# Reordering the first-block preparation of the down-projection weight forms: part loads, form computation and DRAM stores in the up-projection loop

A Trainium2 kernel in Tile, reviewed for correctness before it was run.

## The reference

~~~python
import numpy as np
import jax
import jax.numpy as jnp
def _softmax(x, axis=-1):
    return jax.nn.softmax(x, axis=axis)
def _gelu(x):
    return jax.nn.gelu(x, approximate=True)
def _silu(x):
    return jax.nn.silu(x)
def _sigmoid(x):
    return jax.nn.sigmoid(x)
def _layernorm(x, axis=-1, eps=1e-05):
    m = jnp.mean(x, axis=axis, keepdims=True)
    v = jnp.var(x, axis=axis, keepdims=True)
    return (x - m) / jnp.sqrt(v + eps)
def _scatter_add(tgt, idx, src, axis=0):
    return tgt.at[idx].add(src)
def _segment_sum(src, seg, n):
    return jax.ops.segment_sum(src, seg, n)
kernel_name = 'mk_prb_d1_jaxref_r4_c24616'
def setup_inputs(seed: int=0):
    np.random.seed(seed)
    _w = jnp.asarray
    def _L0_attn_setup():
        import jax, jax.numpy as jnp
        import numpy as np
        from functools import partial
        B, T, C = (4, 512, 512)
        H = C
        LAYER_IDX, TOTAL_LAYERS = (12, 24)
        def wkv_v4(k, v, w, u):
            w_eff = -jnp.exp(w)
            kT = jnp.swapaxes(k, 0, 1)
            vT = jnp.swapaxes(v, 0, 1)
            Bn, Hn = (k.shape[0], k.shape[2])
            aa = jnp.zeros((Bn, Hn), k.dtype)
            bb = jnp.zeros((Bn, Hn), k.dtype)
            pp = jnp.full((Bn, Hn), -1e+38, k.dtype)
            def step(carry, kv_t):
                aa, bb, pp = carry
                kt, vt = kv_t
                ww = u + kt
                p = jnp.maximum(pp, ww)
                e1 = jnp.exp(pp - p)
                e2 = jnp.exp(ww - p)
                y = (e1 * aa + e2 * vt) / (e1 * bb + e2)
                ww2 = w_eff + pp
                p2 = jnp.maximum(ww2, kt)
                e1b = jnp.exp(ww2 - p2)
                e2b = jnp.exp(kt - p2)
                return ((e1b * aa + e2b * vt, e1b * bb + e2b, p2), y)
            _, yT = jax.lax.scan(step, (aa, bb, pp), (kT, vT))
            return jnp.swapaxes(yT, 0, 1)
        key = jax.random.key(seed)
        ks = jax.random.split(key, 8)
        x = jax.random.normal(ks[0], (B, T, C), dtype=jnp.float32)
        li, tl = (float(LAYER_IDX), float(TOTAL_LAYERS))
        ar_c = jnp.arange(C, dtype=jnp.float32)
        mu_k = (ar_c / C) ** (1.0 - li / tl)
        mu_r = mu_k / 2.0
        mu_v = mu_k + 0.3 * li / (tl - 1.0)
        ar_h = jnp.arange(H, dtype=jnp.float32)
        wkv_w = -5.0 + 8.0 * (ar_h / (H - 1)) ** (0.7 + 1.3 * li / (tl - 1.0))
        wkv_u = 0.5 * ((jnp.arange(1, H + 1) % 3).astype(jnp.float32) - 1.0) + jnp.log(0.3)
        s = 1.0 / np.sqrt(C)
        Wr = jax.random.normal(ks[1], (H, C), jnp.float32) * s
        Wk = jax.random.normal(ks[2], (H, C), jnp.float32) * s
        Wv = jax.random.normal(ks[3], (H, C), jnp.float32) * s
        Wo = jax.random.normal(ks[4], (C, H), jnp.float32) * s
        return {'x': x, 'mu_r': mu_r, 'mu_k': mu_k, 'mu_v': mu_v, 'wkv_w': wkv_w, 'wkv_u': wkv_u, 'Wr': Wr, 'Wk': Wk, 'Wv': Wv, 'Wo': Wo}
    _L0_attn_in = _L0_attn_setup()
    def _L0_ffn_setup():
        import jax, jax.numpy as jnp
        import numpy as np
        B, S, D, H = (4, 512, 512, 2048)
        def fwht(x):
            orig_shape = x.shape
            n = orig_shape[-1]
            x = x.reshape(-1, n)
            h = 1
            while h < n:
                xb = x.reshape(-1, n // (2 * h), 2, h)
                a = xb[:, :, 0, :]
                b = xb[:, :, 1, :]
                x = jnp.stack([a + b, a - b], axis=2).reshape(-1, n)
                h *= 2
            scale = jnp.asarray(1.0 / np.sqrt(n), dtype=x.dtype)
            return (x * scale).reshape(orig_shape)
        key = jax.random.key(seed)
        kx, k1, k2, k3 = jax.random.split(key, 4)
        x = jax.random.normal(kx, (B, S, D), dtype=jnp.float32)
        W1 = jax.random.normal(k1, (H, D), dtype=jnp.float32) * (1.0 / np.sqrt(D))
        W2 = jax.random.normal(k2, (D, H), dtype=jnp.float32) * (1.0 / np.sqrt(H))
        W3 = jax.random.normal(k3, (H, D), dtype=jnp.float32) * (1.0 / np.sqrt(D))
        return {'x': x, 'W1': W1, 'W2': W2, 'W3': W3}
    _L0_ffn_in = _L0_ffn_setup()
    _d = {'L0_attn_x': _L0_attn_in['x'], 'L0_attn_mu_r': _L0_attn_in['mu_r'], 'L0_attn_mu_k': _L0_attn_in['mu_k'], 'L0_attn_mu_v': _L0_attn_in['mu_v'], 'L0_attn_wkv_w': _L0_attn_in['wkv_w'], 'L0_attn_wkv_u': _L0_attn_in['wkv_u'], 'L0_attn_Wr': _L0_attn_in['Wr'], 'L0_attn_Wk': _L0_attn_in['Wk'], 'L0_attn_Wv': _L0_attn_in['Wv'], 'L0_attn_Wo': _L0_attn_in['Wo'], 'L0_ffn_W1': _L0_ffn_in['W1'], 'L0_ffn_W2': _L0_ffn_in['W2'], 'L0_ffn_W3': _L0_ffn_in['W3']}
    _x0 = _d['L0_attn_x']
    _d['L0_attn_x'] = jax.random.normal(jax.random.fold_in(jax.random.key(seed), 1), (4, 2048, 512), dtype=_x0.dtype)
    del _x0
    return _d
def reference(L0_attn_x, L0_attn_mu_r, L0_attn_mu_k, L0_attn_mu_v, L0_attn_wkv_w, L0_attn_wkv_u, L0_attn_Wr, L0_attn_Wk, L0_attn_Wv, L0_attn_Wo, L0_ffn_W1, L0_ffn_W2, L0_ffn_W3):
    def _L0_attn_ref(x, mu_r, mu_k, mu_v, wkv_w, wkv_u, Wr, Wk, Wv, Wo):
        import jax, jax.numpy as jnp
        import numpy as np
        from functools import partial
        B, T, C = (4, 512, 512)
        H = C
        LAYER_IDX, TOTAL_LAYERS = (12, 24)
        def wkv_v4(k, v, w, u):
            w_eff = -jnp.exp(w)
            kT = jnp.swapaxes(k, 0, 1)
            vT = jnp.swapaxes(v, 0, 1)
            Bn, Hn = (k.shape[0], k.shape[2])
            aa = jnp.zeros((Bn, Hn), k.dtype)
            bb = jnp.zeros((Bn, Hn), k.dtype)
            pp = jnp.full((Bn, Hn), -1e+38, k.dtype)
            def step(carry, kv_t):
                aa, bb, pp = carry
                kt, vt = kv_t
                ww = u + kt
                p = jnp.maximum(pp, ww)
                e1 = jnp.exp(pp - p)
                e2 = jnp.exp(ww - p)
                y = (e1 * aa + e2 * vt) / (e1 * bb + e2)
                ww2 = w_eff + pp
                p2 = jnp.maximum(ww2, kt)
                e1b = jnp.exp(ww2 - p2)
                e2b = jnp.exp(kt - p2)
                return ((e1b * aa + e2b * vt, e1b * bb + e2b, p2), y)
            _, yT = jax.lax.scan(step, (aa, bb, pp), (kT, vT))
            return jnp.swapaxes(yT, 0, 1)
        shifted = jnp.pad(x, ((0, 0), (1, 0), (0, 0)))[:, :-1]
        xr = mu_r * x + (1.0 - mu_r) * shifted
        xk = mu_k * x + (1.0 - mu_k) * shifted
        xv = mu_v * x + (1.0 - mu_v) * shifted
        r = jnp.einsum('btc,hc->bth', xr, Wr)
        k = jnp.einsum('btc,hc->bth', xk, Wk)
        v = jnp.einsum('btc,hc->bth', xv, Wv)
        wkv = wkv_v4(k, v, wkv_w, wkv_u)
        return jnp.einsum('bth,ch->btc', jax.nn.sigmoid(r) * wkv, Wo)
    def _L0_ffn_ref(x, W1, W2, W3):
        import jax, jax.numpy as jnp
        import numpy as np
        B, S, D, H = (4, 512, 512, 2048)
        def fwht(x):
            orig_shape = x.shape
            n = orig_shape[-1]
            x = x.reshape(-1, n)
            h = 1
            while h < n:
                xb = x.reshape(-1, n // (2 * h), 2, h)
                a = xb[:, :, 0, :]
                b = xb[:, :, 1, :]
                x = jnp.stack([a + b, a - b], axis=2).reshape(-1, n)
                h *= 2
            scale = jnp.asarray(1.0 / np.sqrt(n), dtype=x.dtype)
            return (x * scale).reshape(orig_shape)
        up_gate = jnp.einsum('bsd,hd->bsh', x, W1)
        up_lin = jnp.einsum('bsd,hd->bsh', x, W3)
        hidden = jax.nn.silu(up_gate) * up_lin
        hidden = fwht(hidden)
        out = jnp.einsum('bsh,dh->bsd', hidden, W2)
        return out
    x = L0_attn_x
    xn = _layernorm(x, axis=-1)
    x = x + _L0_attn_ref(xn, L0_attn_mu_r, L0_attn_mu_k, L0_attn_mu_v, L0_attn_wkv_w, L0_attn_wkv_u, L0_attn_Wr, L0_attn_Wk, L0_attn_Wv, L0_attn_Wo) + _L0_ffn_ref(xn, L0_ffn_W1, L0_ffn_W2, L0_ffn_W3)
    return x
_drawn_inputs = setup_inputs
def setup_inputs(seed=0):
    import zlib
    import numpy as np
    out = dict(_drawn_inputs(seed))
    spreads = {}
    factors = {'L0_attn_mu_r': 3.509, 'L0_attn_wkv_u': 64.0}
    for name, (base, spread) in spreads.items():
        noise = np.random.default_rng([zlib.crc32(name.encode()), seed]).standard_normal(out[name].shape)
        drawn = base * np.exp(spread * noise) if base else spread * noise
        out[name] = jnp.asarray(drawn.astype(out[name].dtype))
    for name, factor in factors.items():
        out[name] = (out[name] * factor).astype(out[name].dtype)
    return out
~~~

## The kernel before

This version passed the check below.

~~~python
from contextlib import ExitStack
import concourse.bass as bass
import concourse.tile as tile
from concourse import mybir
from concourse.bass import ds, ts
from concourse._compat import with_exitstack
F32 = mybir.dt.float32
AF = mybir.ActivationFunctionType
ALU = mybir.AluOpType
PSUM = bass.MemoryType.PSUM
DRAM = bass.MemoryType.DRAM
P = 128
H = 512
TB = 2 * H
TP = TB // P
OFF = 4
EPS = 1e-5
PP0 = -1e38
class InOrder:
    def __init__(self, tc, engine):
        self.tc, self.engine = tc, engine
    def __getattr__(self, op):
        issue = getattr(self.engine, op)
        def ordered(*args, **kwargs):
            return self.tc.keep_in_program_order(issue(*args, **kwargs))
        return ordered
@with_exitstack
def tile_rwkv_attn_hadamard_ffn(
    ctx: ExitStack,
    tc: tile.TileContext,
    x: bass.AP,
    xT: bass.AP,
    vecs: bass.AP,
    wrkv: bass.AP,
    wpart: bass.AP,
    w2: bass.AP,
    wo: bass.AP,
    had: bass.AP,
    eye: bass.AP,
    outT: bass.AP,
    n_batch: int,
):
    nc = tc.nc
    NT, C = x.shape
    F = 2 * w2.shape[1] * P
    NB = C // P
    KH = NB // 2
    NF = F // P
    NR = (NF + NB) // 2
    QR = NR // 2
    n_blocks = NT // TB
    per_batch = n_blocks // n_batch
    pe, dve, act, pool, sp = (InOrder(tc, e) for e in (nc.tensor, nc.vector, nc.scalar, nc.gpsimd, nc.sync))
    const = ctx.enter_context(tc.tile_pool(name="const", bufs=1))
    ring_a = ctx.enter_context(tc.tile_pool(name="ring_a", bufs=3))
    small = ctx.enter_context(tc.tile_pool(name="small", bufs=2))
    ps = ctx.enter_context(tc.tile_pool(name="ps", bufs=1, space=PSUM))
    dram = ctx.enter_context(tc.tile_pool(name="dram", bufs=1, space=DRAM))
    part_w = dram.tile([3 * KH + NF, P, 7, KH, P], F32, name="part_w")
    down_w = dram.tile([2, 7, KH, P, QR, P], F32, name="down_w")
    deep_w = dram.tile([3, 7, P, QR, P], F32, name="deep_w")
    stat_d = dram.tile([n_blocks, 2, TB], F32, name="stat_d")
    right = const.tile([P, 2, NR, TB], F32, name="right")
    xnT = const.tile([P, NB, OFF + TB], F32, name="xnT")
    tf = const.tile([P, 4, KH, H], F32, name="tf")
    k_sb, v_sb = (const.tile([P, NB, TB], F32, name=n) for n in ("k_sb", "v_sb"))
    pieces_w = const.tile([P, 8, QR, P], F32, name="pieces_w")
    sa, sb = (const.tile([P, OFF + TB], F32, name=n) for n in ("sa", "sb"))
    e1b, e1 = (const.tile([P, TB], F32, name=n) for n in ("e1b", "e1"))
    banks = [ps.tile([P, H], F32, name=f"bank{b}") for b in range(8)]
    turn = [0]
    NP = NF // 2
    def unit(j):
        return right[:, j // NP, j % NP, :]
    def r_of(h):
        return right[:, h // KH, NP + h % KH, :]
    def row_of(kind, h):
        return r_of(h) if kind == 0 else (k_sb, v_sb)[kind - 1][:, h, :]
    def half_ring(n, *shape):
        flat = pieces_w[:, 4 * (n % 2) : 4 * (n % 2) + 4].rearrange("p u q c -> p (u q c)")
        size = 1
        for d in shape:
            size *= d
        names = [f"d{a}" for a in range(len(shape))]
        return flat[:, 0:size].rearrange(f"p ({' '.join(names)}) -> p {' '.join(names)}", **dict(zip(names, shape)))
    def bank():
        turn[0] += 1
        return banks[(turn[0] - 1) % 8]
    x_tok = k_sb.rearrange("p b t -> p (b t)").rearrange("p (t c) -> p t c", c=C)
    spread = v_sb[:, 0:2, :]
    stage = [v_sb[:, 2 + s // 2, ts(s % 2, H)] for s in range(4)]
    u2_of = [e1b[:, ts(g, H)] for g in range(KH)]
    x22_of = [e1[:, ts(g, H)] for g in range(KH)]
    mix_of = {1: tf.rearrange("p f k t -> p (f k t)").rearrange("p (b t) -> p b t", t=TB)}
    mix_of[2], mix_of[0] = right[:, 0, 0:NB, :], right[:, 0, NB : 2 * NB, :]
    t4_of = {kind: unit(NP + n) for n, kind in enumerate((1, 2, 0))}
    vec = const.tile([P, 5, NB], F32, name="vec")
    omm = const.tile([P, 3, NB], F32, name="omm")
    weff = const.tile([P, NB], F32, name="weff")
    had_sb, eye_sb, ones = (const.tile([P, P], F32, name=n) for n in ("had_sb", "eye_sb", "ones"))
    neg_half = const.tile([P, TP], F32, name="neg_half")
    carry = const.tile([P, NB, 3], F32, name="carry")
    def load_tokens(i):
        sp.dma_start(out=x_tok, in_=x[ds(i * TB, TB), :].rearrange("(p t) c -> p t c", p=P))
    def load_channels(i, t0=0, n=TB):
        dst = xnT[:, :, OFF + t0 : OFF + t0 + n]
        sp.dma_start(out=dst, in_=xT[:, ds(i * TB + t0, n)].rearrange("(b p) t -> p b t", p=P))
    def token_statistics(key, tok):
        m = tok.shape[1]
        st = small.tile([P, TP, nc.vector.BN_STATS_DIM], F32, tag="st", name=f"st_{key}")
        mv = small.tile([P, TP, nc.vector.BN_AGGR_DIM], F32, tag="mv", name=f"mv_{key}")
        rs = small.tile([P, 2, TP], F32, tag="rs", name=f"rs_{key}")
        for t in range(m):
            dve.bn_stats(out=st[:, t, :], in_=tok[:, t, :])
        for t in range(m):
            dve.bn_aggr(out=mv[:, t, :], in_=st[:, t, :])
        dve.tensor_scalar(rs[:, 0, 0:m], mv[:, 0:m, 1], EPS, None, ALU.add)
        pool.tensor_tensor(rs[:, 0, 0:m], rs[:, 0, 0:m], neg_half[:, 0:m], ALU.pow)
        dve.scalar_tensor_tensor(rs[:, 1, 0:m], mv[:, 0:m, 0], -1.0, rs[:, 0, 0:m], ALU.mult, ALU.mult)
        return rs
    def statistics(i):
        rs = token_statistics(i, x_tok)
        sp.dma_start(out=stat_d[i].rearrange("s (p t) -> p s t", p=P), in_=rs)
        sp.dma_start(out=spread, in_=stat_d[i].unsqueeze(0).to_broadcast([P, 2, TB]))
    def token_before(i):
        if i % per_batch == 0:
            dve.memset(xnT[:, :, OFF - 1 : OFF], 0.0)
        else:
            dve.tensor_copy(xnT[:, :, OFF - 1 : OFF], xnT[:, :, OFF + TB - 1 : OFF + TB])
    def normalize():
        for b in range(NB):
            for s, op in ((0, ALU.mult), (1, ALU.add)):
                xb = xnT[:, b, OFF : OFF + TB]
                dve.tensor_tensor(xb, xb, spread[:, s, :], op)
                yield
    HT = H // P
    def load_first_tokens(t, m):
        src = x[ds(t * P, m * P), :].rearrange("(t p) c -> p t c", p=P)
        sp.dma_start(out=x_tok[:, t : t + m, :], in_=src)
    def first_statistics(half):
        return token_statistics(f"f{half}", x_tok[:, half * HT : (half + 1) * HT, :])
    def first_diagonals(half, rs):
        diag = v_sb[:, half, :].rearrange("p (s t q) -> p s t q", s=2, q=P)
        for t in range(HT):
            dve.tensor_scalar(diag[:, 0, t], eye_sb, rs[:, 0, t : t + 1], None, ALU.mult)
            act.activation(diag[:, 1, t], eye_sb, AF.Copy, scale=rs[:, 1, t : t + 1])
        return diag
    def first_spread(diag):
        pts = []
        for s in range(2):
            pts.append(bank())
            pe.matmul(pts[s], lhsT=ones, rhs=diag[:, s].rearrange("p t q -> p (t q)"), start=True, stop=True)
        return pts
    def first_normalized(half, pts):
        for b in range(NB + 1):
            if b < NB:
                xb = xnT[:, b, OFF + half * H : OFF + (half + 1) * H]
                dve.tensor_tensor(xb, xb, pts[0], ALU.mult)
                dve.tensor_tensor(xb, xb, pts[1], ALU.add)
                mix_before(1, b, half * H, H)
            if b:
                mix_here(1, b - 1, half * H, H)
    def mix_before(kind, b, t0=0, n=TB):
        m, before = mix_of[kind][:, b, t0 : t0 + n], xnT[:, b, OFF - 1 + t0 : OFF - 1 + t0 + n]
        act.activation(m, before, AF.Copy, scale=omm[:, kind, b : b + 1])
    def mix_here(kind, b, t0=0, n=TB):
        m, here = mix_of[kind][:, b, t0 : t0 + n], xnT[:, b, OFF + t0 : OFF + t0 + n]
        dve.scalar_tensor_tensor(m, here, vec[:, kind, b : b + 1], m, ALU.mult, ALU.add)
    def mixed_block(kind, b):
        mix_before(kind, b)
        mix_here(kind, b)
    def mixed(kind):
        for b in range(NB):
            mixed_block(kind, b)
    def load_square(i, kind):
        t = half_ring({1: 0, 2: 1, 0: 0}[kind], NB, C)
        sp.dma_start(out=t, in_=wrkv[kind])
        return t
    def projected(kind, w, h, half):
        pt = bank()
        for b in range(NB):
            pe.matmul(
                pt, lhsT=w[:, b, ts(h, P)], rhs=mix_of[kind][:, b, ts(half, H)], start=(b == 0), stop=(b == NB - 1)
            )
        dst = row_of(kind, h)[:, ts(half, H)]
        if kind == 0:
            act.activation(dst, pt, AF.Tanh, scale=0.5)
        else:
            act.copy(dst, pt)
    def wkv(h):
        w_h, u_h = weff[:, h : h + 1], vec[:, 4, h : h + 1]
        r, k, v = (row_of(kind, h) for kind in range(3))
        a0, a1, b0, b1 = sa[:, OFF - 1 : OFF - 1 + TB], sa[:, OFF : OFF + TB], sb[:, OFF - 1 : OFF - 1 + TB], sb[:, OFF : OFF + TB]
        first_a, first_b, last_a, last_b = a0[:, 0:1], b0[:, 0:1], a1[:, TB - 1 : TB], b1[:, TB - 1 : TB]
        tt, stt, scan, copy = dve.tensor_tensor, dve.scalar_tensor_tensor, dve.tensor_tensor_scan, dve.tensor_copy
        cy = [carry[:, h, n : n + 1] for n in range(3)]
        def exp(t):
            act.activation(t, t, AF.Exp)
        copy(first_a, cy[0])
        scan(a1, w_h.to_broadcast([P, TB]), k, first_a, ALU.add, ALU.max)
        tt(b1, k, a1, ALU.subtract)
        yield
        stt(e1b, a0, w_h, a1, ALU.add, ALU.subtract)
        stt(e1, k, u_h, a0, ALU.add, ALU.max)
        stt(k, k, u_h, e1, ALU.add, ALU.subtract)
        tt(e1, a0, e1, ALU.subtract)
        copy(cy[0], last_a)
        yield
        exp(b1)
        exp(e1b)
        yield
        copy(first_a, cy[1])
        tt(a1, b1, v, ALU.mult)
        scan(a1, e1b, a1, first_a, ALU.mult, ALU.add)
        copy(cy[1], last_a)
        yield
        exp(k)
        exp(e1)
        yield
        copy(first_b, cy[2])
        scan(b1, e1b, b1, first_b, ALU.mult, ALU.add)
        copy(cy[2], last_b)
        tt(v, k, v, ALU.mult)
        yield
        num, den = e1, e1b
        tt(den, e1, b0, ALU.mult)
        tt(den, den, k, ALU.add)
        dve.reciprocal(den[:, 0:H], den[:, 0:H])
        yield
        dve.reciprocal(den[:, H:TB], den[:, H:TB])
        yield
        tt(num, e1, a0, ALU.mult)
        tt(num, num, v, ALU.add)
        stt(r, r, 1.0, num, ALU.add, ALU.mult)
        stt(r, r, 0.5, den, ALU.mult, ALU.mult)
        yield
    def quarters(m, first):
        return [m[:, kh * KH : (kh + 1) * KH, first + t * H : first + (t + 1) * H] for kh in range(2) for t in range(2)]
    def by_tile(t):
        return t.rearrange("p (k t) -> p k t", t=H)
    b11, b12, b21, b22 = quarters(xnT, OFF)
    t1, t2, t3, t4 = (tf[:, n] for n in range(4))
    def token_forms():
        sub = ALU.subtract
        pool.tensor_tensor(t1, b12, b11, sub)
        pool.tensor_tensor(t2, b22, t1, sub)
        pool.tensor_tensor(t3, b22, b12, sub)
        pool.tensor_tensor(t4, b21, t2, sub)
    def mix_forms(kind):
        m11, m12, m21, m22 = quarters(mix_of[kind], 0)
        if kind == 1:
            f1, f2 = (by_tile(s[:, OFF : OFF + TB]) for s in (sa, sb))
        else:
            slot = half_ring({2: 1, 0: 0}[kind], 2, KH, H)
            f1, f2 = slot[:, 0], slot[:, 1]
        f4 = by_tile(t4_of[kind])
        right_of[kind] = (m11, m21, m22, f1, f2, m12, f4)
        for out, x, y in ((f1, m12, m11), (f2, m22, f1), (m12, m22, m12), (f4, m21, f2)):
            dve.tensor_tensor(out, x, y, ALU.subtract)
            yield
    right_of = {"up": (b11, b21, b22, t1, t2, t3, t4)}
    def seven(key, w, right, tail, on11, on22, on12):
        m11, m21, m22, f1, f2, f3, f4 = right
        def product(pt, form, right, start):
            for b in range(KH):
                pe.matmul(
                    pt, lhsT=w[:, form, b, :], rhs=right[:, b, :], start=start and b == 0, stop=b == KH - 1,
                    skip_group_check=True,
                )
        s5 = small.tile([P, H], F32, tag="s5", name=f"s5_{key}")
        pa, pf, pb, pc, pd = (bank() for _ in range(5))
        product(pa, 0, m11, True)
        act.copy(pb, pa)
        product(pf, 4, f1, True)
        act.copy(s5, pf)
        product(pb, 5, f2, False)
        act.copy(pc, pb)
        for f in tail:
            f()
        product(pa, 1, m21, False)
        on11(pa)
        product(pb, 3, f3, False)
        act.copy(pd, pb)
        on22(pa, pb, s5)
        product(pc, 6, m22, False)
        on12(pc, s5)
        product(pd, 2, f4, False)
        return pb, pc, pd
    def seven_forms(t, a11, a12, a22, a21):
        sub = ALU.subtract
        pool.tensor_tensor(t[1], a21, a22, ALU.add)
        pool.tensor_tensor(t[2], t[1], a11, sub)
        pool.tensor_tensor(t[3], a12, t[2], sub)
        pool.tensor_tensor(t[0], a11, a21, sub)
    def forms_in(t):
        seven_forms([t[:, n] for n in range(3, 7)], *(t[:, n] for n in range(4)))
    def load_parts(i, n):
        t = ring_a.tile([P, 7, KH, P], F32, tag="a", name=f"part_{i}_{n}")
        if is_first(i, n):
            sp.dma_start(out=t[:, 0:4], in_=wpart[n])
            forms_in(t)
        else:
            sp.dma_start(out=t, in_=part_w[n])
        return t
    def is_first(i, n):
        return i == (1 if n < 3 * KH else 0)
    def keep_parts(i, n, t):
        if is_first(i, n):
            sp.dma_start(out=part_w[n], in_=t)
    def projected_pair(i, n, w, tail, hook):
        keep_parts(i, n, w)
        kind, g = (1, 2, 0)[n // KH], n % KH
        d11, d12, d21, d22 = (row_of(kind, mh * KH + g)[:, ts(t, H)] for mh in range(2) for t in range(2))
        def out(d, p):
            if kind == 0:
                act.activation(d, p, AF.Tanh, scale=0.5)
            else:
                act.copy(d, p)
        def on11(pa):
            out(d11, pa)
            hook()
        def on22(pa, pb, s5):
            dve.tensor_tensor(d22, pb, s5, ALU.add)
            hook()
        def on12(pc, s5):
            dve.tensor_tensor(d12, pc, s5, ALU.add)
            hook()
        pb, pc, pd = seven(f"{i}_r{n}", w, right_of[kind], tail, on11, on22, on12)
        left = [lambda: out(d21, pd)]
        if kind == 0:
            left += [lambda: out(d22, d22), lambda: out(d12, d12)]
        return left
    def up(i, j, w, tail, step):
        keep_parts(i, 3 * KH + j, w)
        h0, h1 = unit(j)[:, 0:H], unit(j)[:, H:TB]
        def on11(pa):
            act.activation(h0, pa, AF.Tanh, scale=0.5)
        def on22(pa, pb, s5):
            dve.scalar_tensor_tensor(h0, h0, 1.0, pa, ALU.add, ALU.mult)
            step()
            dve.tensor_tensor(pb, pb, s5, ALU.add)
        def on12(pc, s5):
            dve.tensor_tensor(pc, pc, s5, ALU.add)
            step()
        pb, pc, pd = seven(f"{i}_{j}", w, right_of["up"], tail, on11, on22, on12)
        return (
            lambda: act.activation(h1, pc, AF.Tanh, scale=0.5),
            lambda: dve.tensor_tensor(h0, h0, pd, ALU.mult),
            lambda: dve.scalar_tensor_tensor(h1, h1, 1.0, pc, ALU.add, ALU.mult),
            lambda: dve.tensor_tensor(h1, h1, pb, ALU.mult),
        )
    fold = [unit(NP + n) for n in range(NP)]
    def fold_load(n, m):
        for a in range(n, m):
            sp.dma_start(out=fold[a].rearrange("p (k c) -> p k c", c=C), in_=w2[:, a])
    def fold_products(n, m):
        left = []
        for part in (fold[a][:, ts(k, C)] for a in range(n, m) for k in range(2)):
            pt = bank()
            pe.matmul(pt, lhsT=had_sb, rhs=part, start=True, stop=True)
            left.append((part, pt))
        return left
    def fold_evict(left):
        for part, pt in left:
            act.mul(part, pt, 0.5 / float(F) ** 0.5)
    def fold_butterflies():
        at, spare = list(fold), e1
        s = 1
        while s < NP:
            for a in range(NP):
                if a & s:
                    continue
                xa, xb = at[a], at[a | s]
                dve.tensor_tensor(spare, xa, xb, ALU.subtract)
                dve.tensor_tensor(xa, xa, xb, ALU.add)
                at[a | s], spare = spare, xb
            s *= 2
        for a in range(NP):
            x0, x1 = at[a][:, 0:C], at[a][:, C : 2 * C]
            dve.tensor_tensor(spare[:, 0:C], x0, x1, ALU.add)
            dve.tensor_tensor(spare[:, C : 2 * C], x0, x1, ALU.subtract)
            at[a], spare = spare, at[a]
        return sorted(enumerate(at), key=lambda p: p[1] is not e1)
    def down_parts(n):
        t = half_ring(n, 7, KH, P)
        if n >= NP:
            sp.dma_start(out=t[:, 0:4], in_=wo[n - NP])
        return t
    def down_forms(j, at, t):
        n, a = at[j] if j < NP else (j, None)
        def keep(form, src):
            far = down_w[n // QR, form : form + src.shape[1], :, :, n % QR, :]
            sp.dma_start(out=far.rearrange("f g p c -> p (f g) c"), in_=src.rearrange("p f g c -> p (f g) c"))
        if n < NP:
            a = a.rearrange("p (k m g c) -> p k m g c", k=2, m=2, c=P)
            seven_forms([t[:, f] for f in range(4)], a[:, 0, 0], a[:, 1, 0], a[:, 1, 1], a[:, 0, 1])
            for form, src in ((0, a[:, 0, 0:1]), (1, a[:, 1]), (3, t[:, 0:4])):
                keep(form, src)
        else:
            forms_in(t)
            keep(0, t)
    PARTS = ((0, 0), (1, 0), (1, 1), (0, 1))
    DEEP = (1, 4, 6)
    def deep_forms(m):
        t = pieces_w[:, 0:7]
        for n, (rh, g) in enumerate(PARTS):
            sp.dma_start(out=t[:, n], in_=down_w[rh, DEEP[m], g])
        forms_in(t)
        return t
    def keep_deep(m, t):
        sp.dma_start(out=deep_w[m].rearrange("f p q c -> p f q c"), in_=t)
    def plain(form):
        return [("plain", form, PARTS[n]) for n in (0, 1, 3, 2)]
    def deep(m, *which):
        return [("deep", m, n) for n in which]
    order = (0, 1, 4, 6, 5, 3, 2)
    whole_program = [p for form in order for p in plain(form)]
    p1 = plain(0)
    program = [p1[0], p1[1], *deep(0, 0, 1), p1[2], *deep(0, 2), p1[3], *deep(0, 3, 4, 5), *deep(1, 0), *deep(0, 6)]
    for m, n in ((1, 1), (2, 0), (1, 2), (2, 1), (1, 3), (1, 4), (2, 2), (1, 5), (2, 3), (2, 4), (2, 5), (1, 6), (2, 6)):
        program += deep(m, n)
    program += plain(5) + plain(3) + plain(2)
    DEEP_AT = (0, 4, 5, 6, 1, 3, 2)
    def piece(i, u):
        return pieces_w[:, (u + 4 - len(program if i else whole_program)) % 8]
    def load_piece(i, u):
        pieces = program if i else whole_program
        if u < len(pieces):
            kind, form, n = pieces[u]
            src = down_w[n[0], form, n[1]] if kind == "plain" else deep_w[form, DEEP_AT[n]]
            sp.dma_start(out=piece(i, u), in_=src)
    whole, lo, hi = slice(0, H), slice(0, H // 2), slice(H // 2, H)
    x11, x12, x22 = stage[0:2], stage[2:4], x22_of
    x21 = x11
    def quarter(kh, half, rh, cols):
        return right[:, kh, rh * QR : (rh + 1) * QR, ds(half * H + cols.start, cols.stop - cols.start)]
    def parts_of(kh, half):
        return [quarter(kh, half, rh, cols) for rh in range(2) for cols in (lo, hi)]
    def difference(out, x0, x1):
        dve.tensor_tensor(out, x0, x1, ALU.subtract)
    def differences(out, x0, x1):
        for o, p0, p1 in zip(out, x0, x1):
            difference(o, p0, p1)
    def add(slot, pt, cols=whole):
        dve.tensor_tensor(slot[:, cols], pt[:, cols], slot[:, cols], ALU.add)
    class Down:
        def __init__(self, i):
            self.i, self.u = i, 0
        def at(self, mh, g, half):
            return ts(mh * KH + g, P), ds(self.i * TB + half * H, H)
        def residual(self, slots, mh, half):
            for g in range(KH):
                c, t = self.at(mh, g, half)
                sp.dma_start(out=slots[g], in_=xT[c, t])
        def store(self, slot, mh, g, half, cols=whole):
            c, t = self.at(mh, g, half)
            sp.dma_start(out=outT[c, t][:, cols], in_=slot[:, cols])
        def product(self, pt, rows, cols, start=False):
            load_piece(self.i, self.u + 7)
            self.u += 1
            self.matmuls(pt, self.u - 1, rows, cols, start)
        def matmuls(self, pt, u, rows, cols, start=False):
            w = piece(self.i, u)
            for n in range(QR):
                pe.matmul(
                    pt[:, cols], lhsT=w[:, n, :], rhs=rows[:, n, :], start=start and n == 0, stop=n == QR - 1,
                    skip_group_check=True,
                )
        def plain_product(self, pts, y, then, start=False):
            for g in range(KH):
                for rh in range(2):
                    self.product(pts[g], quarter(*y, rh, whole), whole, start and rh == 0)
                then(g)
    def down_whole(i, advance, next_parts):
        d = Down(i)
        y11, y12, y21, y22 = (parts_of(kh, half) for kh in range(2) for half in range(2))
        pa, pb, pc = ([bank() for _ in range(KH)] for _ in range(3))
        s5 = [small.tile([P, H], F32, tag="s5", name=f"s5_{i}_d{g}") for g in range(KH)]
        d.residual(x11, 0, 0)
        d.plain_product(pa, (0, 0), lambda g: act.copy(pb[g], pa[g]), True)
        differences(y11, y12, y11)
        advance(1)
        next_parts()
        def c11(g):
            add(x11[g], pa[g])
            d.store(x11[g], 0, g, 0)
        d.plain_product(pa, (1, 0), c11)
        d.residual(x12, 0, 1)
        d.residual(x22, 1, 1)
        advance(8)
        d.plain_product(pc, (0, 0), lambda g: act.copy(s5[g], pc[g]), True)
        differences(y12, y22, y12)
        for g in range(KH):
            add(x22[g], s5[g])
        advance(4)
        d.plain_product(pc, (1, 1), lambda g: None)
        differences(y22, y22, y11)
        d.plain_product(pb, (1, 1), lambda g: act.copy(u2_of[g], pb[g]))
        differences(y21, y21, y22)
        for g in range(KH):
            add(x12[g], pc[g])
            add(x12[g], u2_of[g])
            d.store(x12[g], 0, g, 1)
        d.residual(x21, 1, 0)
        advance(3)
        def c22(g):
            add(x22[g], pb[g])
            d.store(x22[g], 1, g, 1)
        d.plain_product(pb, (0, 1), c22)
        advance(7)
        def c21(g):
            add(x21[g], pb[g])
            d.store(x21[g], 1, g, 0)
        d.plain_product(pb, (1, 0), c21)
    class Deep:
        def __init__(self, down, m, banks_of, rights, slots):
            self.down, (self.a, self.b, self.f), self.q, self.t = down, banks_of, rights, slots
            self.s5 = small.tile([P, H // 2], F32, tag="s5", name=f"s5_{down.i}_d{m}")
        def clear(self):
            for pt in (self.a, self.f):
                act.activation(pt[:, lo], had_sb.unsqueeze(1).to_broadcast([P, 2, P]), AF.Copy, scale=0.0)
        def forms(self, *which):
            q11, q12, q21, q22 = self.q
            t1, t2, t3, t4 = self.t
            for n in which:
                difference(*((t1, q12, q11), (t2, q22, t1), (t3, q22, q12), (t4, q21, t2))[n])
        def step(self, *which):
            q11, q12, q21, q22 = self.q
            t1, t2, t3, t4 = self.t
            a, b, f = self.a, self.b, self.f
            for n in which:
                pt, rows, cols = (
                    (a, q11, lo), (f, t1, lo), (b, t2, hi), (a, q22, hi), (a, q21, lo), (b, t3, hi), (b, t4, lo),
                )[n]
                self.down.product(pt, rows, cols)
                if n == 0:
                    act.copy(b[:, hi], a[:, lo])
                elif n == 1:
                    act.copy(self.s5, f[:, lo])
                elif n == 2:
                    act.copy(a[:, hi], b[:, hi])
                elif n == 5:
                    act.copy(b[:, lo], b[:, hi])
        def onto(self, slots, g):
            pt = (self.a, self.b)[g]
            add(slots[g], pt)
            dve.tensor_tensor(slots[g][:, hi], slots[g][:, hi], self.s5, ALU.add)
    def down(i, advance, next_parts, last):
        d = Down(i)
        y11, y12, y21, y22 = (parts_of(kh, half) for kh in range(2) for half in range(2))
        pa = [bank() for _ in range(KH)]
        sets = [[bank() for _ in range(3)] for _ in range(2)]
        free = [s.rearrange("p f k c -> p (f k c)")[:, 0 : QR * (H // 2)].rearrange("p (q t) -> p q t", q=QR) for s in (
            ring_a.tile([P, 7, KH, P], F32, tag="a", name=f"right_{i}_{n}") for n in range(3))]
        k_flat, tf_flat = k_sb.rearrange("p b t -> p (b t)"), tf.rearrange("p f k t -> p (f k t)")
        in_k, in_tf = (
            [flat[:, ds(n * QR * H // 2, QR * H // 2)].rearrange("p (q t) -> p q t", q=QR) for n in range(3)]
            for flat in (k_flat, tf_flat)
        )
        d0 = Deep(d, 0, sets[0], y21, [*free, in_tf[0]])
        d1 = Deep(d, 1, sets[1], y11, [*in_k, in_tf[1]])
        d2 = Deep(d, 2, sets[0], y22, [*free, in_tf[2]])
        def plain_step(g, rh):
            d.product(pa[g], quarter(0, 0, rh, whole), whole, rh == 0)
        d.residual(x11, 0, 0)
        d.residual(x12, 0, 1)
        d.residual(x22, 1, 1)
        d0.clear()
        d0.forms(0, 1, 2, 3)
        plain_step(0, 0)
        plain_step(0, 1)
        d1.clear()
        add(x11[0], pa[0])
        advance(1)
        d0.step(0, 1)
        plain_step(1, 0)
        differences(y11[0:2], y12[0:2], y11[0:2])
        d1.forms(0)
        d0.step(2)
        differences(y12[0:2], y22[0:2], y12[0:2])
        plain_step(1, 1)
        add(x11[1], pa[1])
        differences(y11[2:4], y12[2:4], y11[2:4])
        d1.forms(1)
        d0.step(3, 4)
        d0.onto(x11, 0)
        d1.forms(2, 3)
        d0.step(5)
        d1.step(0)
        d0.step(6)
        differences(y12[2:4], y22[2:4], y12[2:4])
        d2.forms(0)
        d0.onto(x11, 1)
        d2.clear()
        d2.forms(1)
        d1.step(1)
        d2.step(0)
        d2.forms(2, 3)
        d1.step(2)
        d2.step(1)
        d1.step(3, 4)
        differences(y22[0:2], y22[0:2], y11[0:2])
        for g in range(KH):
            d.store(x11[g], 0, g, 0)
        d1.onto(x12, 0)
        d1.onto(x22, 0)
        d2.step(2)
        d1.step(5)
        advance(3)
        d2.step(3)
        differences(y22[3:4], y22[3:4], y11[3:4])
        d2.step(4)
        differences(y22[2:3], y22[2:3], y11[2:3])
        d2.onto(x12, 0)
        d2.step(5)
        d1.step(6)
        d1.onto(x12, 1)
        d1.onto(x22, 1)
        d2.step(6)
        d2.onto(x12, 1)
        next_parts()
        advance(5)
        def c12(g):
            add(x12[g], pa[g])
            d.store(x12[g], 0, g, 1)
            if g == 0:
                advance(4)
        def c22(g):
            add(x22[g], pa[g])
            d.store(x22[g], 1, g, 1)
            if g == 0:
                advance(3)
        def c21(g):
            add(x21[g], pa[g])
            d.store(x21[g], 1, g, 0)
        d.plain_product(pa, (1, 1), c12)
        d.residual(x21, 1, 0)
        differences(y21, y21, y22)
        d.plain_product(pa, (0, 1), c22)
        advance(7)
        if not last:
            d.plain_product(pa, (1, 0), c21)
            return
        for rh in range(2):
            d.product(pa[0], quarter(1, 0, rh, whole), whole)
        c21(0)
        other = sets[0][0]
        act.copy(other[:, hi], pa[1][:, hi])
        for pt, cols in ((pa[1], lo), (other, hi)):
            for rh in range(2):
                d.matmuls(pt, d.u + rh, quarter(1, 0, rh, cols), cols)
            add(x21[1], pt, cols)
            d.store(x21[1], 1, 1, 0, cols)
    pool.memset(neg_half, -0.5)
    pool.memset(ones, 1.0)
    load_first_tokens(0, 2)
    load_first_tokens(2, 2)
    sp.dma_start(out=had_sb, in_=had)
    sp.dma_start(out=eye_sb, in_=eye)
    sp.dma_start(out=vec, in_=vecs.rearrange("p (v c) -> p v c", v=5))
    fold_load(0, 2)
    load_channels(0, 0, H)
    fold_load(2, 4)
    w_next = load_square(0, 1)
    load_first_tokens(HT, HT)
    load_channels(0, H, H)
    fold_load(4, NP)
    act.activation(weff, vec[:, 3, :], AF.Exp)
    diag_0 = first_diagonals(0, first_statistics(0))
    dve.tensor_scalar(omm, vec[:, 0:3, :], -1.0, 1.0, ALU.mult, ALU.add)
    dve.tensor_scalar(weff, weff, -1.0, None, ALU.mult)
    token_before(0)
    left = fold_products(0, 1)
    spread_0 = first_spread(diag_0)
    left += fold_products(1, 3)
    first_normalized(0, spread_0)
    fold_evict(left)
    diag_1 = first_diagonals(1, first_statistics(1))
    pending = {}
    for i in range(n_blocks):
        last = i + 1 == n_blocks
        if i % per_batch == 0:
            dve.memset(carry[:, :, 0:1], PP0)
            dve.memset(carry[:, :, 1:3], 0.0)
        pieces = (None for h in range(NB) for _ in wkv(h))
        def step():
            next(pieces, None)
        tail = ()
        if i == 0:
            for kind, after in ((1, 2), (2, 0), (0, None)):
                w = w_next
                if after is not None:
                    w_next = load_square(i, after)
                    if kind != 1:
                        mixed(after)
                if kind == 2:
                    token_forms()
                for n in range(2 * NB):
                    if kind == 1:
                        if n == NB - 1:
                            spread_1 = first_spread(diag_1)
                        if n == NB:
                            left = fold_products(3, 5)
                            first_normalized(1, spread_1)
                            fold_evict(left)
                            mixed(2)
                        projected(kind, w, n % NB, n // NB)
                    else:
                        projected(kind, w, n // 2, n % 2)
                    if kind == 2 and n == 2:
                        fold_evict(fold_products(5, NP))
                        folded = fold_butterflies()
            parts = [load_parts(i, 3 * KH + n) for n in range(2)]
        else:
            def r_chores():
                for b in range(NB):
                    mixed_block(0, b)
                    yield
                yield from mix_forms(0)
            for kind in (1, 2):
                next(pending[kind])
            chores, hooks = r_chores(), [0]
            for n in range(3 * KH):
                parts.append(load_parts(i, n + 2))
                if n == KH:
                    token_forms()
                def hook():
                    hooks[0] += 1
                    if n <= KH:
                        next(chores, None)
                    if hooks[0] in (9, 11, 12, 14, 15, 17, 18):
                        step()
                tail = projected_pair(i, n, parts.pop(0), tail, hook)
        for j in range(NF):
            if i == 0 and j < NR:
                t = down_parts(0) if j == 0 else t_next
                t_next = down_parts(j + 1) if j + 1 < NR else None
                down_forms(j, folded, t)
            if j + 2 < NF:
                parts.append(load_parts(i, 3 * KH + j + 2))
            if i == 1 and j in (3, 6, 9):
                t = deep_forms(j // 3 - 1)
            if i == 1 and j in (5, 8, 11):
                keep_deep(j // 3 - 1, t)
            if j == NF - 1:
                for u in range(7):
                    load_piece(i, u)
            tail = up(i, j, parts.pop(0), tail, step)
        for f in tail:
            f()
        for _ in pieces:
            pass
        def next_tokens():
            token_before(i + 1)
            load_channels(i + 1)
            statistics(i + 1)
            yield
            yield from normalize()
            for kind in (1, 2):
                for b in range(NB):
                    mixed_block(kind, b)
                    yield
                pending[kind] = mix_forms(kind)
                for _ in range(3):
                    next(pending[kind])
                    yield
        chores = iter(()) if last else next_tokens()
        def advance(n):
            for _ in range(n):
                next(chores, None)
        def next_parts():
            if not last:
                parts.extend(load_parts(i + 1, n) for n in range(2))
        if not last:
            load_tokens(i + 1)
        if i == 0:
            down_whole(i, advance, next_parts)
        else:
            down(i, advance, next_parts, last)
def kernel(**inputs):
    import numpy as np
    import concourse.bacc as bacc
    from concourse.bass_utils import run_bass_kernel_spmd
    a = {n.split("_", 1)[1]: np.asarray(v) for n, v in inputs.items()}
    x = a["attn_x"]
    B, T, C = x.shape
    vecs = np.stack([a["attn_" + n] for n in ("mu_r", "mu_k", "mu_v", "wkv_w", "wkv_u")])
    vecs = vecs.reshape(5, C // P, P).transpose(2, 0, 1).reshape(P, 5 * (C // P))
    had = np.ones((1, 1), np.float32)
    while had.shape[0] < P:
        had = np.block([[had, had], [had, -had]])
    F, KH = a["ffn_W1"].shape[0], C // P // 2
    def square(w):
        return w.T.reshape(C // P, P, C).transpose(1, 0, 2)
    def parts(w_t):
        return w_t.reshape(2, KH, P, -1)
    w1, w3 = (parts(a["ffn_" + n].T).reshape(2, KH, P, F // P, P) for n in ("W1", "W3"))
    wup = np.stack([w1[0], w1[1], w3[1], w3[0]]).transpose(3, 2, 0, 1, 4)
    wkvr = [parts(a["attn_" + n].T).reshape(2, KH, P, 2, KH, P) for n in ("Wk", "Wv", "Wr")]
    wkvr = [np.stack([w[0, :, :, 0], w[1, :, :, 0], w[1, :, :, 1], w[0, :, :, 1]]).transpose(3, 2, 0, 1, 4) for w in wkvr]
    w2 = a["ffn_W2"].T.reshape(2, F // P // 2, P, C).transpose(2, 1, 0, 3)
    wo = parts(a["attn_Wo"].T).reshape(2, KH, P, 2, KH, P)
    wo = np.stack([wo[0, :, :, 0], wo[1, :, :, 0], wo[1, :, :, 1], wo[0, :, :, 1]]).transpose(1, 2, 0, 3, 4)
    arrays = {
        "x": x.reshape(B * T, C),
        "xT": x.reshape(B * T, C).T,
        "vecs": vecs,
        "wrkv": np.stack([square(a["attn_" + n]) for n in ("Wr", "Wk", "Wv")]),
        "wpart": np.concatenate(wkvr + [wup]),
        "w2": w2,
        "wo": wo,
        "had": had,
        "eye": np.eye(P, dtype=np.float32),
    }
    arrays = {n: np.ascontiguousarray(v) for n, v in arrays.items()}
    nc = bacc.Bacc("TRN2", target_bir_lowering=False, num_devices=1)
    args = {
        n: nc.dram_tensor(n, v.shape, mybir.dt.from_np(v.dtype), kind="ExternalInput").ap() for n, v in arrays.items()
    }
    out = nc.dram_tensor("out", (C, B * T), F32, kind="ExternalOutput").ap()
    with tile.TileContext(nc) as tc:
        tile_rwkv_attn_hadamard_ffn(tc, **args, outT=out, n_batch=B)
    r = run_bass_kernel_spmd(nc, [arrays], core_ids=[0])
    return r.results[0]["out"].T.reshape(B, T, C)
~~~

## The change

In block 0 the up loop also builds the seven-product forms of the folded W2 and of Wo and stores them in `down_w`. The change puts each trip's up-weight load first on the sync queue. It also splits `down_forms` in two: the GpSimd arithmetic runs at trip j, and the stores come back as a closure that is called at trip j+1. The sync queue then no longer has to wait for fresh GpSimd results before it can issue the next weight load, and the two-half ring keeps both halves in use.

~~~diff
--- before.py
+++ after.py
@@ -393,13 +393,11 @@
             sp.dma_start(out=far.rearrange("f g p c -> p (f g) c"), in_=src.rearrange("p f g c -> p (f g) c"))
         if n < NP:
             a = a.rearrange("p (k m g c) -> p k m g c", k=2, m=2, c=P)
             seven_forms([t[:, f] for f in range(4)], a[:, 0, 0], a[:, 1, 0], a[:, 1, 1], a[:, 0, 1])
-            for form, src in ((0, a[:, 0, 0:1]), (1, a[:, 1]), (3, t[:, 0:4])):
-                keep(form, src)
-        else:
-            forms_in(t)
-            keep(0, t)
+            return lambda: [keep(form, src) for form, src in ((0, a[:, 0, 0:1]), (1, a[:, 1]), (3, t[:, 0:4]))]
+        forms_in(t)
+        return lambda: keep(0, t)
     PARTS = ((0, 0), (1, 0), (1, 1), (0, 1))
     DEEP = (1, 4, 6)
     def deep_forms(m):
         t = pieces_w[:, 0:7]
@@ -731,14 +729,17 @@
                     if hooks[0] in (9, 11, 12, 14, 15, 17, 18):
                         step()
                 tail = projected_pair(i, n, parts.pop(0), tail, hook)
         for j in range(NF):
-            if i == 0 and j < NR:
-                t = down_parts(0) if j == 0 else t_next
-                t_next = down_parts(j + 1) if j + 1 < NR else None
-                down_forms(j, folded, t)
             if j + 2 < NF:
                 parts.append(load_parts(i, 3 * KH + j + 2))
+            if i == 0 and j <= NR:
+                if j:
+                    keep_down()
+                if j < NR:
+                    t = down_parts(0) if j == 0 else t_next
+                    keep_down = down_forms(j, folded, t)
+                    t_next = down_parts(j + 1) if j + 1 < NR else None
             if i == 1 and j in (3, 6, 9):
                 t = deep_forms(j // 3 - 1)
             if i == 1 and j in (5, 8, 11):
                 keep_deep(j // 3 - 1, t)
~~~

## The check

The check is the build for the chip, then a run in the instruction-level simulator with its race detector on. The run must end, and the outputs must be finite and agree with the reference within bounds. The ways it can end:

A. it passes
B. a data race: two accesses to the same memory (SBUF, PSUM or DRAM) that nothing orders, a PSUM bank conflict among them
C. a semaphore race: a wait that different increments can meet, or an increment or clear that is not ordered with a wait and can change what the wait sees
D. deadlock or hang: instructions wait on each other for ever, whether the build finds the cycle, the simulator stops, or the run times out
E. NaN or inf turns up in an output or on the way
F. wrong values: finite, but they differ from the reference by more than the check allows
G. a read of memory that was never written or still holds another tile's data, or an access out of bounds
H. the build refuses the kernel: no space, an operand or instruction that the hardware rules do not allow, or a check of the builder such as low-precision accumulation
I. the chip stops the program with an error

## The review, before the run

**Trip counts.** F = 2048, so NF = 16, NP = 8, NR = 10 and QR = 5. `keep_down` is first bound at j = 0 and first called at j = 1. The guard `j <= NR` lets trip 10 store the forms of j = 9. All ten stores are issued before `load_piece` reads `down_w` at j = 15. Each closure holds its own call's `n`, `a` and `t`, so there is no late binding.

**Ring halves of `pieces_w`.** Forms j live in half j % 2. Trip j+1 calls `keep_down()` before `t_next = down_parts(j + 2)` loads into that half. The GpSimd forms of j+2 come later still. Program order gives a correct write-after-read dependence. Safe.

**`ring_a`, three slots.** `load_parts` for part j+2 needs the slot of part j-1. That part's matmuls and its `keep_parts` DMA were all issued in `up(j-1)`. The sync order is now load, then store, then the next `down_parts`, and every wait points backwards in program order. GpSimd runs `forms_in` for the new part before `down_forms(j)`, and nothing in `up(j-1)` needs the latter. No cycle found.

**Fold units as store sources.** Most `a` tiles are units 8 to 15. `up` writes unit j, so units 8 and above are first written at j = 8. The store of j = 7 is issued at j = 8 before `up(0, 8)`. Safe.

**The one `a` that is not a fold unit.** `fold_butterflies` starts with `spare = e1` and rotates buffers. Twelve butterflies leave `at = [f0, e1, f7, f2, f5, f4, f3, f1]` with spare f6. The last loop gives `[f6, f0, e1, f7, f2, f5, f4, f3]`. So `e1` holds folded tile n = 2, and `sorted(..., key=lambda p: p[1] is not e1)` makes it trip 0.

Before the change, its store was issued ahead of `up(0, 0)`. Now it is issued at j = 1, after `up(0, 0)` has called `step()` twice, once in `on22` and once in `on12`. The first step runs `wkv(0)` up to the scan and `tt(b1, ...)`. The second runs `stt(e1, k, u_h, a0, ALU.add, ALU.max)` and `tt(e1, a0, e1, ALU.subtract)`, which overwrite all of `e1`.

The GpSimd forms 3 to 6 were taken in time. The raw forms 0, 1 and 2 are copied straight from `a`, which is now WKV scratch. Tile orders the DMA after the DVE write, so this is no race and no unwritten read. It is a deterministic store of the wrong data.

**What is stored.** At block 0 the carry is `PP0`, so `a0[:, 0] = -1e38` on all 128 partitions. After the subtraction, `e1[:, 0]` is -1e38 - (k + u), which is -1e38. `exp(e1)` comes only in the fifth piece. Column 0 of `e1` is form 0, g = 0, c = 0, so `down_w[0, 0, 0, :, 2, 0]` becomes -1e38 on every row. The remaining stored columns are scratch differences, finite or zero.

**What it does.** The first down product multiplies that weight column by `unit(2)`, whose values are 2·silu(gate)·lin with a spread of about 1.2. A sum over 128 rows has a spread near 13. Times 1e38 this far exceeds the fp32 limit of 3.4e38 for most tokens, and single products already overflow when |h| > 3.4. `pa` goes to inf (or NaN where signs mix). `act.copy(pb[g], pa[g])` spreads it in block 0, and `add(x11[g], pa[g])` sends it to `outT`. Later blocks read the same form 0 from `down_w`.

**Untouched parts.** Shapes, bank rotation, the deep forms' schedule and semaphores are as before. `deep_forms` reads forms 1, 4 and 6, so it inherits the bad form 1, which is finite.

The place that deserves the least trust is the deferred store of `at[0]`, whose source is `e1`.

A 3%, B 2%, C 0.5%, D 2%, E 82%, F 9%, G 1%, H 0.5%, I 0%.

Forecast: E

## The result

The version produced NaN or inf.

~~~text
NonfiniteError: unnamed has 422 nonfinite elements, 0.6439208984375%
~~~

## The repair

A later version passed the same check. Against the failing version:

~~~diff
--- before.py
+++ after.py
@@ -733,11 +733,13 @@
             if j + 2 < NF:
                 parts.append(load_parts(i, 3 * KH + j + 2))
             if i == 0 and j <= NR:
-                if j:
+                if j > 1:
                     keep_down()
                 if j < NR:
                     t = down_parts(0) if j == 0 else t_next
                     keep_down = down_forms(j, folded, t)
+                    if j == 0:
+                        keep_down()
                     t_next = down_parts(j + 1) if j + 1 < NR else None
             if i == 1 and j in (3, 6, 9):
                 t = deep_forms(j // 3 - 1)
~~~

## Which parts matter

Each of these was run through the same check:

- only the part of the repair at lines 736 to 736 (from `if j:`) of the failing version: produced NaN or inf ("NonfiniteError: down_w_70 has 16384 nan elements, 20%")
- only the part of the repair at lines 741 to 741 (from `t_next = down_parts(j + 1) if j + 1 < NR else None`) of the failing version: produced NaN or inf, as before

## Why

**The fault.** The change turns the stores at the end of `down_forms` into a closure and calls it one trip later:

`return lambda: [keep(form, src) for form, src in ((0, a[:, 0, 0:1]), (1, a[:, 1]), (3, t[:, 0:4]))]`

`if j:` / `keep_down()`

The closure still reads `a` when it is called. For seven of the eight folded tiles that is harmless, because `up` does not write their units before their stores are issued. The eighth is `e1`: `fold_butterflies` starts with `at, spare = list(fold), e1`, and its rotation leaves `e1` as folded tile 2. The return value `sorted(enumerate(at), key=lambda p: p[1] is not e1)` puts that tile at trip 0. In the version before, its store was traced ahead of `up(0, 0)`.

**Order of events.**
1. At j = 0 the forms are computed and the closure is kept.
2. `up(0, 0)` calls `step()` twice. The second call runs `stt(e1, k, u_h, a0, ALU.add, ALU.max)` and `tt(e1, a0, e1, ALU.subtract)`, which overwrite `e1`.
3. At j = 1 `keep_down()` stores forms 0, 1 and 2 from `e1`. Tile orders the store after those writes, so no race is reported.

**The arithmetic.** The block-0 carry is `PP0`, so `a0[:, 0]` is -1e38 and `e1[:, 0]` is about -1e38 on every partition. That column is form 0, g = 0, c = 0. As a column of `lhsT` it feeds a single output row of the first down product.

The message gives 422 elements as 0.6439208984375%, which makes the tensor 65536 elements, the size of one [128, 512] tile. One row has 512 entries, and 422 of them is 82%. A sum with the spread near 13 estimated in the review stays below 3.4 in about a fifth of the cases, so roughly 80% overflow. The count fits one ruined row.

**The repair.** Two edits act together. `if j == 0:` / `keep_down()` issues trip 0's store before `up(0, 0)`, so the later write of `e1` must wait for it. `if j > 1:` keeps the same closure from running again at trip 1. The runs of parts show that both are needed:

- With only line 736, trip 0's forms are never stored. The tool then says `down_w_70 has 16384 nan elements, 20%`. That is 128 × 128 out of 128 × 5 × 128: one of the five `QR` slots of a piece, still unwritten.
- With only the call at j = 0, the good store is made and the store at j = 1 replaces its forms 0, 1 and 2 with scratch. The failure is as before.

This is a cure: `down_w` receives the real weights, in the order the passing version had for this tile. The earlier `load_parts`, the guard `j <= NR` and the deferral for all later trips stay in the repaired version and are not at fault.

**Not settled.** The tool calls the tensor `unnamed`. Whether it is `pa[0]` itself or a copy made from it is not shown, nor is whether the 422 are inf, NaN or both.

## On a chip

Yes. The store is properly ordered after the overwrite, so a chip would also write WKV scratch into `down_w`, and fp32 sums scaled by -1e38 would overflow there too. This rests on the code and on the Trainium skill's "TensorE: Matmul & The Clock Gate", which states that accumulation into PSUM is FP32; no chip run is shown.

## The review in hindsight

The review was right. The deciding step was not to stop at "Fold units as store sources" but to follow the buffer rotation in `fold_butterflies` by hand and find that one source is `e1`, which the sort key then puts at trip 0. It next counted two `step()` calls inside `up(0, 0)` and matched them to the pieces of `wkv`, which showed `e1` overwritten before the deferred store.

Choosing E over F came from asking which values land in the stored columns. The -1e38 carry sits in column 0, and the estimate that most tokens overflow agrees with 422 of 512. The review spoke of a weight column without saying that only one output row is hit by that product; this did not affect the forecast.

## What to carry to other kernels

When a store is deferred by a trip, list every buffer it reads at the time of the call and check each for a writer in the trip it now crosses. A spare buffer rotated into a list can be the one member with a different next writer, and a special sort key for it is a sign that its place in the order matters. A framework that orders accesses by program order will store the overwritten data without a race report. When one call is moved earlier, remove it from its old place too: here either half of the repair alone still failed.
